# A change to a kernel

A Trainium2 kernel in Tile for eight cores. Each change is traced through the code before it is run; then its result is given, and at the end why.

## The inputs

From the reference program:

~~~python
kernel_name = 'mk_hybrid_d1_jaxref_r4_96247f'
~~~

The reference program's inputs, by name, type and shape, before any split over the cores:

~~~text
L0_attn_a_x: bfloat16 [16, 512, 256]
L0_attn_a_ln_gamma: bfloat16 [256]
L0_attn_a_ln_beta: bfloat16 [256]
L0_attn_a_Wq: bfloat16 [256, 256]
L0_attn_a_bq: bfloat16 [256]
L0_attn_a_Wk: bfloat16 [256, 256]
L0_attn_a_bk: bfloat16 [256]
L0_attn_a_Wv: bfloat16 [256, 256]
L0_attn_a_bv: bfloat16 [256]
L0_attn_a_Wo: bfloat16 [256, 256]
L0_attn_a_bo: bfloat16 [256]
L0_attn_b_Wq: bfloat16 [256, 256]
L0_attn_b_bq: bfloat16 [256]
L0_attn_b_Wk: bfloat16 [256, 256]
L0_attn_b_bk: bfloat16 [256]
L0_attn_b_Wv: bfloat16 [256, 256]
L0_attn_b_bv: bfloat16 [256]
L0_attn_b_Wo: bfloat16 [256, 256]
L0_attn_b_bo: bfloat16 [256]
L0_attn_b_pos_bias: bfloat16 [16, 1023]
L0_ffn_w_gate: bfloat16 [704, 256]
L0_ffn_w_up: bfloat16 [704, 256]
L0_ffn_w_down: bfloat16 [256, 704]
~~~

## The kernel

This version passes the check below. Parts that the changes do not touch are left out, as marked.

~~~python
import numpy as np
import ml_dtypes
import concourse.bass as bass
import concourse.tile as tile
from concourse import mybir
F32 = mybir.dt.float32
BF = mybir.dt.bfloat16
FP16 = mybir.dt.float16
U16 = mybir.dt.uint16
AF = mybir.ActivationFunctionType
ALU = mybir.AluOpType
AX = mybir.AxisListType
PSUM = bass.MemoryType.PSUM
D = 256
L = 512
H = 16
FF = 704
NB = FF // 16
EPS = 1e-5
NEG = -1.0e9
PFX_A = "L0_attn_a_"
PFX_B = "L0_attn_b_"
STAND_BETA = 0.05
MAGIC = 1.5 * 2.0**32
def input_shard_spec():
    return {"L0_attn_a_x": (("core_a", "core_b", "hbm"), None, None)}
def _bf(a):
    return np.asarray(a, np.float32).astype(ml_dtypes.bfloat16)
# ... lines 29 to 39 left out
        for cc in range(2):
# ... lines 41 to 70 left out
def load_consts(k):
# ... lines 72 to 75 left out
    for group, names in (("c0", first), ("c1", later)):
        arr = np.concatenate([cs[n] for n in names], axis=1)
        d = nc.inline_tensor(arr, name="cst_" + group)
        t = cp.tile(list(arr.shape), BF, name=group)
# ... lines 80 to 85 left out
    for n in ("rope", "small"):
        d = nc.inline_tensor(cs[n], name="cst_" + n)
        t = cp.tile(list(cs[n].shape), F32, name=n)
# ... lines 89 to 97 left out
def mm_tile(k, shape, dt, name):
    return k.pmm.tile(shape, dt, name=name, tag="mm")
def row_to_col(k, dst_ap, row_ap):
    nc = k.nc
    n = row_ap.shape[1] // 128
    ps = mm_tile(k, [128, n], F32, "r2c")
    for i in range(n):
        nc.tensor.matmul(
            ps[:, i : i + 1], lhsT=row_ap[:, i * 128 : (i + 1) * 128], rhs=k.ones[0:1, 0:1], start=True, stop=True
        )
    nc.vector.tensor_copy(dst_ap, ps[:, :])
def prep_a(k, ins):
    nc, cp, sp = k.nc, k.const, k.prep
    k.wA = {}
    for n in ("Wq", "Wk", "Wv"):
        k.wA[n] = cp.tile([128, 2, D], BF, name="wA_" + n)
    k.brow = sp.tile([1, 8, 128], BF, name="browA", tag="browA")
    k.bvA = cp.tile([1, D], BF, name="bvA")
    k.gam = cp.tile([128, D], BF, name="gam")
    k.bet = cp.tile([128, D], BF, name="bet")
    def ld_w(n):
        nc.sync.dma_start(out=k.wA[n][:], in_=ins[PFX_A + n][:, :].rearrange("(k p) o -> p k o", p=128))
    def ld_row(dst, n):
        nc.sync.dma_start(out=dst, in_=ins[PFX_A + n][:].rearrange("(a f) -> a f", a=1))
    def ld_bcast(dst, n):
        src = ins[PFX_A + n][:]
        nc.scalar.dma_start(out=dst[:], in_=bass.AP(src.tensor, src.offset, [[0, 128], [1, D]]))
# ... lines 125 to 135 left out
def bias_a(k):
    nc = k.nc
    for n in ("Wq", "Wk"):
        t = k.wA[n]
        r = k.const.tile([128, 2, D], BF, name="wAr_" + n)
# ... lines 141 to 148 left out
    k.bA = k.const.tile([128, 8], F32, name="bA")
    row_to_col(k, k.bA[:], k.brow[:].rearrange("a c f -> a (c f)"))
def load_wo(k, ins):
    nc, cp, sp = k.nc, k.const, k.prep
    k.rawWo = wo = sp.tile([128, 4, D], BF, name="raw_Wo", tag="wopad")
    nc.gpsimd.memset(wo[:], 0.0)
    src = ins[PFX_A + "Wo"][:, :].rearrange("(c x u p d) o -> x p d c u o", c=2, x=2, u=2, p=2)
    for r in range(4):
        for c in range(2):
            nc.sync.dma_start(out=wo[32 * r : 32 * r + 16, 2 * c : 2 * c + 2, :], in_=src[r // 2, r % 2][:, c])
    k.rowboA = sp.tile([1, D], BF, name="rowboA")
    nc.sync.dma_start(out=k.rowboA[:], in_=ins[PFX_A + "bo"][:].rearrange("(a f) -> a f", a=1))
def prep_wo(k):
    nc, cp, wo = k.nc, k.const, k.rawWo
    k.woA = cp.tile([128, 4, D], BF, name="woA")
    for q in range(4):
        nc.gpsimd.tensor_copy(k.woA[:, q, :].rearrange("p (t b) -> p t b", t=16), wo[:, q, :].rearrange("p (b t) -> p t b", t=16))
    k.boA = perm_row(k, "A", k.rowboA[:])
    yield 0.0, 0.0, 2.5
def perm_row(k, tagn, row):
    out = k.const.tile([1, D], BF, name="bo" + tagn)
    k.nc.vector.tensor_copy(out[:].rearrange("a (t b) -> a t b", t=16), row.rearrange("a (b t) -> a t b", t=16))
    return out
def load_b(k, ins):
    nc, cp, sp = k.nc, k.const, k.prep
    k.rawB = {}
    for n in ("Wq", "Wk", "Wv", "Wo"):
        t = sp.tile([128, 2, D], BF, name="rawB_" + n)
# ... lines 177 to 183 left out
    k.rowsB = sp.tile([1, 3 * D], BF, name="rowsB")
    for i, n in enumerate(("bq", "bk", "bo")):
        nc.sync.dma_start(out=k.rowsB[:, i * D : (i + 1) * D], in_=ins[PFX_B + n][:].rearrange("(a f) -> a f", a=1))
    k.bvB = cp.tile([1, D], BF, name="bvB")
# ... lines 188 to 190 left out
    for c in range(8):
        t = cp.tile([128, 960], BF, name=f"T{c}")
# ... lines 193 to 196 left out
def prep_b(k):
    nc, cp, sp = k.nc, k.const, k.prep
    k.wB = {}
    rows = k.rowsB
    prow = sp.tile([1, 4 * D], BF, name="prowB")
    nc.gpsimd.memset(prow[:], 0.0)
    for n in ("Wq", "Wk", "Wv", "Wo"):
        t = k.rawB[n]
        if n == "Wo":
            tp = sp.tile([128, 2, 512], BF, name="padB_" + n, tag="wopad")
            nc.gpsimd.memset(tp[:], 0.0)
            for o in range(2):
                nc.gpsimd.tensor_copy(
                    tp[:, o, :].rearrange("p (h e) -> p h e", e=32)[:, :, 0:16], t[:, o, :].rearrange("p (h e) -> p h e", e=16)
                )
            nk = 4
        else:
            tp = sp.tile([128, 2, D], BF, name="permB_" + n, tag="perm")
            for o in range(2):
                nc.gpsimd.tensor_copy(tp[:, o, :].rearrange("p (t b) -> p t b", t=16), t[:, o, :].rearrange("p (b t) -> p t b", t=16))
            nk = 2
        pad = n in ("Wq", "Wk")
        wt = cp.tile([128, nk, 512 if pad else D], BF, name="wB_" + n)
        if pad:
            nc.gpsimd.memset(wt[:], 0.0)
        yield 0.0, 0.0, 4.0
        ps = mm_tile(k, [128, nk, D], BF, "wBt")
        for kk in range(nk):
            for o in range(2):
                nc.tensor.transpose(ps[:, kk, o * 128 : (o + 1) * 128], tp[:, o, kk * 128 : (kk + 1) * 128], k.ident)
        if pad:
            for kk in range(2):
                nc.vector.tensor_copy(
                    wt[:, kk, :].rearrange("p (h e) -> p h e", e=32)[:, :, 0:16], ps[:, kk, :].rearrange("p (h e) -> p h e", e=16)
                )
        else:
            nc.vector.tensor_copy(wt[:], ps[:])
        k.wB[n] = wt
        yield 0.4, 0.6, 1.0
    for i, n in enumerate(("bq", "bk")):
        pv = prow[:, i * 512 : (i + 1) * 512].rearrange("a (h e) -> a h e", e=32)
        nc.vector.tensor_copy(pv[:, :, 0:16], rows[:, i * D : (i + 1) * D].rearrange("a (h e) -> a h e", e=16))
        if n == "bk":
            nc.vector.memset(pv[:, :, 16:17], 1.0)
    k.bB = cp.tile([128, 8], F32, name="bB")
    yield 0.0, 0.5, 1.0
    row_to_col(k, k.bB[:], prow[:, :])
    k.boB = perm_row(k, "B", rows[:, 2 * D : 3 * D])
    yield 0.4, 0.3, 0.0
def quant_w(k, src, P, C, N, nm):
# ... lines 247 to 249 left out
    ab = sp.tile([P, C, N], BF, name="qab" + nm)
    v.tensor_scalar(ab[:].bitcast(U16), src[:].bitcast(U16), 0x7FFF, None, ALU.bitwise_and)
    sc = sp.tile([P, C, nb], F32, name="qsc" + nm)
    v.tensor_reduce(sc[:], ab[:].rearrange("p c (b t) -> p c b t", t=16), AX.X, ALU.max)
    v.tensor_scalar(sc[:], sc[:], 1.0 / 6.0, 1e-12, ALU.mult, ALU.max)
    rs = sp.tile([P, C, nb], F32, name="qrs" + nm)
# ... lines 256 to 258 left out
    xs = sp.tile([P, C, N], FP16, name="qxs" + nm)
    out = sp.tile([P, C, N], BF, name="qout" + nm)
# ... lines 261 to 278 left out
def load_ffn(k, ins):
    nc, sp = k.nc, k.prep
    pid = nc.sync.partition_id()
    k.rawgu = sp.tile([88, 2, D], BF, name="raw_gu")
    for w, n in enumerate(("gate", "up")):
        src = ins["L0_ffn_w_" + n][:, :].rearrange("(b c tt) f -> c tt b f", c=8, tt=2)
        for tt in range(2):
            nc.sync.dma_start(out=k.rawgu[tt * 44 : (tt + 1) * 44, w, :], in_=src[bass.ds(pid, 1), tt])
    k.rawd = sp.tile([32, 1, FF], BF, name="raw_d")
    src = ins["L0_ffn_w_down"][:, :].rearrange("(b c tt) f -> c tt b f", c=8, tt=2)
    for tt in range(2):
        nc.sync.dma_start(out=k.rawd[tt * 16 : (tt + 1) * 16, 0, :], in_=src[bass.ds(pid, 1), tt])
def prep_ffn(k):
    nc, cp, sp = k.nc, k.const, k.prep
    mine = sp.tile([128, 544], BF, name="wmine")
    nc.gpsimd.memset(mine[:, 512:544], 0.0)
    qgu = quant_w(k, k.rawgu, 88, 2, D, "gu")
    yield 0.0, 3.5, 0.0
    qd = quant_w(k, k.rawd, 32, 1, FF, "d")
    yield 0.0, 3.5, 0.8
    ps = mm_tile(k, [128, 544], BF, "wt")
    for w in range(2):
        for kk in range(2):
            o = w * 176 + kk * 88
            nc.tensor.transpose(ps[:, o : o + 88], qgu[:, w, kk * 128 : (kk + 1) * 128], k.ident[0:88, 0:88])
    for c in range(6):
        n = 128 if c < 5 else 64
        nc.tensor.transpose(ps[0:n, 352 + 32 * c : 384 + 32 * c], qd[:, 0, c * 128 : c * 128 + n], k.ident[0:32, 0:32])
    nc.scalar.copy(mine[:, 0:512], ps[:, 0:512])
    nc.scalar.copy(mine[0:64, 512:544], ps[0:64, 512:544])
    yield 0.6, 0.0, 1.0
    k.wall = cp.tile([128, 8, 544], BF, name="wall")
    share_weights(k, mine)
    yield 0.0, 0.0, 0.0
def share_weights(k, mine):
    with k.tc.collective(replica_groups=[list(range(8))], shared_outs=[k.wall[:]], sems=1) as cc:
        (recv,) = cc.sems
        inc = cc.remote_dma_broadcast_einops(k.wall[:], mine[:], remote_sem=recv, repeat="R p f -> S p R f")
        cc.wait_inc(recv, inc, acquire=[k.wall[:]])
def w_gu(k, w, kk, n0):
    o = w * 176 + kk * 88
    return k.wall[:, n0 // 88 : n0 // 88 + 4, o : o + 88]
def w_down(k, c, n):
    return k.wall[0:n, :, 352 + 32 * c : 384 + 32 * c]
def ln_stats(k, tiles):
    nc = k.nc
    n = len(tiles)
    st = k.sm.tile([128, n, 6], F32, name="bnst")
    mv = k.sm.tile([128, n, 2], F32, name="bnmv")
# ... lines 328 to 330 left out
    ve = k.sm.tile([128, n], F32, name="bnve")
    rstd = k.sm.tile([128, n], F32, name="bnrs")
    nc.gpsimd.tensor_scalar(ve[:], mv[:, :, 1], EPS, None, ALU.add)
    nc.gpsimd.tensor_tensor(rstd[:], ve[:], k.mhalf[:, 0:n], ALU.pow)
    return mv, rstd
def transpose_in(k, src, xt, n0, eng):
    nc = k.nc
    n = src.shape[1]
    ps = mm_tile(k, [128, 2, n * 128], BF, "tin")
    for i in range(n):
        for kk in range(2):
            nc.tensor.transpose(ps[:, kk, i * 128 : (i + 1) * 128], src[:, i, kk * 128 : (kk + 1) * 128], k.ident)
    dst = xt[:, :, n0 * 128 : (n0 + n) * 128]
    if eng == "act":
        nc.scalar.copy(dst, ps[:])
    else:
        nc.vector.tensor_copy(dst, ps[:])
def proj(k, xt, w, ch, name):
    nc = k.nc
    ps = mm_tile(k, [128, L], F32, name)
    for kk in range(2):
        nc.tensor.matmul(ps[:], lhsT=w[:, kk, ch * 128 : (ch + 1) * 128], rhs=xt[:, kk, :], start=kk == 0, stop=kk == 1)
    return ps
def proj_v(k, xt, wv, bv, vp):
    nc = k.nc
    for j in range(0, 4, 2):
        ps = mm_tile(k, [128, 2, D], F32, "pv")
        for jj in range(2):
            for kk in range(2):
                nc.tensor.matmul(
                    ps[:, jj, :],
                    lhsT=xt[:, kk, (j + jj) * 128 : (j + jj + 1) * 128],
                    rhs=wv[:, kk, :],
                    start=kk == 0,
                    stop=False,
                )
            nc.tensor.matmul(ps[:, jj, :], lhsT=k.ones[0:1, 0:128], rhs=bv[:], start=False, stop=True)
        nc.vector.tensor_copy(
            vp[:, j : j + 2, :].rearrange("p j (h e) -> p j h e", e=32)[:, :, :, 0:16],
            ps[:].rearrange("p j (h e) -> p j h e", e=16),
        )
def qk_a(k, st, add):
    nc = k.nc
    xt = st.xt
    q = k.work.tile([128, 2, L], BF, name="qA", tag="q")
    kt = k.work.tile([128, 4, 2, L], BF, name="kA", tag="k")
    kv = [kt[:, p] for p in range(4)]
    st.q, st.kv = q, kv
    for ch in range(2):
        for i, n in enumerate(("Wq", "Wk")):
            p0 = proj(k, xt, k.wA[n], ch, "p0")
            t1 = k.work.tile([128, L], F32, name="rt1", tag="rt1")
            nc.vector.scalar_tensor_tensor(t1[:], p0[:], k.bA[:, 4 * i + ch : 4 * i + ch + 1], k.cosT, ALU.add, ALU.mult)
            p1 = proj(k, xt, k.wA[n + "r"], ch, "p1")
            t2 = k.work.tile([128, L], F32, name="rt2", tag="rt2")
# ... lines 386 to 388 left out
            else:
                kr = k.work.tile([128, L], BF, name="kr", tag="kr")
                add.tensor_tensor(kr[:], t1[:], t2[:], ALU.add)
                for p in range(4):
                    nc.vector.tensor_scalar(kv[p][:, ch, :], kr[:], k.mA[p], None, ALU.mult)
            yield 0.9, 1.4, 0.0
def qk_b(k, st):
    nc = k.nc
    xt = st.xt
    q = k.work.tile([128, 4, L], BF, name="qB", tag="q")
    kt = k.work.tile([128, 2, 4, L], BF, name="kB", tag="k")
    for c in range(4):
        p0 = mm_tile(k, [128, L], F32, "p0")
        for kk in range(2):
            nc.tensor.matmul(
                p0[:], lhsT=k.wB["Wq"][:, kk, c * 128 : (c + 1) * 128], rhs=xt[:, kk, :], start=kk == 0, stop=False, skip_group_check=True
            )
        sq = k.work.tile([128, L], BF, name="sq", tag="rt1")
        nc.scalar.activation(sq[:], p0[:], AF.Square, bias=k.bB[:, c : c + 1])
        p1 = proj(k, xt, k.wB["Wk"], c, "p1")
        kr = k.work.tile([128, L], BF, name="kr", tag="kr")
        nc.scalar.activation(kr[:], p1[:], AF.Identity, bias=k.bB[:, 4 + c : 5 + c])
        for p in range(2):
            nc.vector.tensor_scalar(kt[:, p, c, :], kr[:], k.mB[p], None, ALU.mult)
        yield 0.9, 0.0, 0.6
        nc.tensor.matmul(p0[:], lhsT=k.blk, rhs=sq[:], start=False, stop=True, skip_group_check=True)
        nc.vector.tensor_scalar(q[:, c, :], p0[:], k.bB[:, c : c + 1], 0.25, ALU.add, ALU.mult)
        yield 0.3, 0.4, 0.0
    st.q, st.kv = q, [kt[:, p] for p in range(2)]
HL = L // 2
FRONT_DVE = 4.0
def scores(k, kind, st, s, ch, jb, ih, i0, quad, p):
# ... lines 421 to 426 left out
    for c in range(2):
        for x in range(2):
            rows = slice(64 * x, 64 * x + 64)
            nc.tensor.matmul(
                s[64 * c : 64 * c + 64, x, i0:HL],
                lhsT=kc[rows, jb * 128 + 64 * c : jb * 128 + 64 * c + 64],
                rhs=qc[rows, q0 + i0 : q0 + HL],
                start=True,
                stop=kind == "A" and jb // 2 != ih,
                tile_position=(64 * x, 64 * c),
            )
    if kind == "A" and jb // 2 != ih:
        return
    for c in range(2):
        for x in range(2):
# ... lines 442 to 444 left out
            else:
                x0 = 448 - 128 * jb - 64 * c + q0
                lhsT, rhs, w = k.j64[rows, :], k.T[2 * (2 * ch + quad) + p][rows, x0 : x0 + HL], HL
            nc.tensor.matmul(
                s[64 * c : 64 * c + 64, x, i0 : i0 + w], lhsT=lhsT, rhs=rhs, start=False, stop=True, tile_position=(64 * x, 64 * c)
            )
def attention(k, kind, st, vp, ih):
    nc = k.nc
    nj = 2 * ih + 2 if kind == "A" else 4
    ob = k.work.tile([128, 4, HL], BF, name="ob", tag="ob")
    def pv(o, pt, ch, jb, i0):
        for quad in range(2):
            for r in range(4):
                h = ch * 8 + (4 * (r // 2) + 2 * quad + r % 2 if kind == "A" else 4 * quad + r)
                nc.tensor.matmul(
                    o[32 * r : 32 * r + 32, quad, i0:HL],
                    lhsT=vp[:, jb, 32 * h : 32 * h + 32],
                    rhs=pt[:, 4 * quad + r, i0:HL],
                    start=(jb == 0 and quad == 0),
                    stop=(jb == nj - 1 and quad == 1),
                    tile_position=(0, 32 * r),
                    skip_group_check=True,
                )
        if jb == nj - 1:
            nc.scalar.copy(ob[:, 2 * ch : 2 * ch + 2, :], o[:])
            if ch == 1:
                st.done[ih] = ob
    for ch in range(2):
        o = k.po.tile([128, 2, HL], F32, name="o")
        for jb in range(nj):
            i0 = max(0, jb * 128 - ih * HL) if kind == "A" else 0
            pt = k.ppool.tile([128, 8, HL], BF, name="pt")
            for quad in range(2):
                s = k.ps.tile([128, 2, 2, HL], F32, name="s")
                for p in range(2):
                    scores(k, kind, st, s[:, :, p, :], ch, jb, ih, i0, quad, p)
                nc.scalar.activation(
                    pt[:, 4 * quad : 4 * quad + 4, i0:HL],
                    s[:].rearrange("m x p f -> m (x p) f")[:, :, i0:HL],
                    AF.Exp,
                    scale=0.25 if kind == "A" else 1.0,
                )
                if quad == 0 and k.pvq:
                    k.pvq.pop(0)()
                if quad == 1:
                    k.pvq.append(lambda o=o, pt=pt, c=ch, j=jb, z=i0: pv(o, pt, c, j, z))
                yield
def safe_attention(k, kind, st, vp, ih):
    nc = k.nc
    ob = k.work.tile([128, 4, HL], BF, name="ob", tag="ob")
    scale = 0.25 if kind == "A" else 1.0
    for ch in range(2):
        o = k.po.tile([128, 2, HL], F32, name="o")
        for b in range(8):
# ... lines 499 to 507 left out
            for i in range(2):
# ... lines 509 to 511 left out
                s = k.ps.tile([128, 2, 2, HL], F32, name="s")[:, 0].rearrange("m p f -> m (p f)")[:, 0:nk]
                nc.tensor.matmul(
                    s, lhsT=qc[rows, q0 : q0 + 128], rhs=kc[rows, 0:nk], start=True, stop=False, tile_position=(64 * x, 0)
                )
                for kb in range(nk // 64 - 2 if kind == "A" else 0, nk // 64):
# ... lines 517 to 519 left out
                    else:
                        x0 = 448 - 64 * kb + q0
                        lhsT, rhs = k.T[2 * (2 * ch + quad) + p][rows, x0 : x0 + 128], k.j64[rows, :]
                    nc.tensor.matmul(
                        s[:, 64 * kb : 64 * kb + 64],
                        lhsT=lhsT,
                        rhs=rhs,
                        start=False,
                        stop=kb == nk // 64 - 1,
                        tile_position=(64 * x, 0),
                    )
                mx = k.sm.tile([128, 1], F32, name="smx")
                nc.vector.reduce_max(mx[:], s, AX.X)
                nc.vector.tensor_scalar(mx[:], mx[:], -scale, None, ALU.mult)
                pt = k.ppool.tile([128, 8, HL], BF, name="pt")
                ptf = pt[:].rearrange("p a f -> p (a f)")
                nc.scalar.activation(ptf[:, 0:nk], s, AF.Exp, scale=scale, bias=mx[:])
                tp = mm_tile(k, [128, L], BF, "spt")
                for jb in range(nj):
                    js = slice(128 * jb, 128 * jb + 128)
                    nc.tensor.transpose(tp[:, js], ptf[:, js], k.ident)
                nc.vector.tensor_copy(ptf[:, L : L + nk], tp[:, 0:nk])
                for jb in range(nj):
                    nc.tensor.matmul(
                        o[32 * r : 32 * r + 32, quad, 128 * i : 128 * i + 128],
                        lhsT=vp[:, jb, 32 * h : 32 * h + 32],
                        rhs=ptf[:, L + 128 * jb : L + 128 * jb + 128],
                        start=quad == 0 and i == 0 and jb == 0,
                        stop=quad == 1 and i == 1 and jb == nj - 1,
                        tile_position=(0, 32 * r),
                        skip_group_check=True,
                    )
        nc.scalar.copy(ob[:, 2 * ch : 2 * ch + 2, :], o[:])
    st.done[ih] = ob
def bad_count(k):
    nc = k.nc
    rd = k.rdall[:].rearrange("p a f -> p (a f)")
    cl = k.work.tile([128, 256], BF, name="rdcl", tag="rt1")
    nc.vector.tensor_scalar(cl[:], rd, 1e30, 1e-30, ALU.min, ALU.max)
    nc.vector.tensor_tensor(cl[:], cl[:], rd, ALU.not_equal)
    bad = k.sm.tile([128, 1], BF, name="bad")
    nc.vector.reduce_max(bad[:], cl[:], AX.X)
    ps = mm_tile(k, [1, 1], F32, "nbad")
    nc.tensor.matmul(ps[:], lhsT=bad[:], rhs=k.ones[:, 0:1], start=True, stop=True)
    n = k.sm.tile([1, 1], mybir.dt.int32, name="nbad")
    nc.vector.tensor_copy(n[:], ps[:])
    return nc.values_load(n[0:1, 0:1], min_val=0, max_val=128)
def flush(k):
    while k.pvq:
        k.pvq.pop(0)()
def epilogue(k, st, ih, wo, bo, res, dst, g, col):
    nc = k.nc
    while st.done[ih] is None:
        yield None
    ob = st.done[ih]
    den = mm_tile(k, [32, 128], F32, "den")
    n = 0
    for c in range(2):
        for q in range(4):
            nc.tensor.matmul(den[:], lhsT=k.dsel[:, c, q, :], rhs=ob[:, q, c * 128 : (c + 1) * 128], start=n == 0, stop=n == 7)
            n += 1
    strip = slice(32 * g, 32 * g + 32)
    rdb = k.rdall[strip, col, :]
    with nc.allow_low_precision("bf16 softmax normaliser"):
        nc.vector.reciprocal(rdb, den[:])
    yield 0.5, 0.9, 0.4
    on = k.work.tile([128, 4, HL], BF, name="on", tag="on")
    for ch in range(2):
        rb = mm_tile(k, [128, 2, HL], F32, "rb")
        for q in range(2):
            for c in range(2):
                nc.tensor.matmul(
                    rb[:, q, c * 128 : (c + 1) * 128], lhsT=k.sel[strip, 2 * ch + q, c, :], rhs=rdb, start=True, stop=True
                )
        nc.vector.tensor_tensor(on[:, 2 * ch : 2 * ch + 2, :], ob[:, 2 * ch : 2 * ch + 2, :], rb[:], ALU.mult)
    yield 0.5, 1.2, 0.3
    ps = mm_tile(k, [128, 2, D], F32, "op")
    for i in range(2):
        for q in range(4):
            nc.tensor.matmul(ps[:, i, :], lhsT=on[:, q, i * 128 : (i + 1) * 128], rhs=wo[:, q, :], start=q == 0, stop=False)
        nc.tensor.matmul(ps[:, i, :], lhsT=k.ones[0:1, 0:128], rhs=bo[:], start=False, stop=True)
    sl = slice(2 * ih, 2 * ih + 2)
    nc.vector.tensor_tensor(dst[:, sl, :], ps[:], res[:, sl, :], ALU.add)
    st.done[ih] = None
def pro_a(k, b, st, again=False):
    nc = k.nc
    xin = k.xin[b]
    g = nc.gpsimd
    sts = k.sm.tile([128, 4, 6], F32, name="bnst")
    mv = k.sm.tile([128, 4, 2], F32, name="bnmv")
    for i in range(4):
        nc.vector.bn_stats(sts[:, i, :], xin[:, i, :])
        nc.vector.bn_aggr(mv[:, i, :], sts[:, i, :])
    t = k.sm.tile([128, 4], F32, name="lt")
    r12 = k.sm.tile([128, 4], F32, name="lr12")
    g.tensor_scalar(t[:], mv[:, :, 1], 1.0 + EPS, EPS * EPS, ALU.mult, ALU.add)
    g.tensor_tensor(r12[:], t[:], k.mhalf, ALU.pow)
    xg = k.resid.tile([128, 4, D], F32, name="xgA", tag="r")
    xh = k.work.tile([128, 4, D], BF, name="xhA", tag="xh")
    for i in range(4):
        nc.vector.scalar_tensor_tensor(xg[:, i, :], xin[:, i, :], mv[:, i, 0:1], k.gam[:], ALU.subtract, ALU.mult)
    for i in range(4):
        nc.vector.scalar_tensor_tensor(xh[:, i, :], xg[:, i, :], r12[:, i : i + 1], k.bet[:], ALU.mult, ALU.add)
    yield 0.0, 5.0, 1.5
    if b == 1 or again:
        nc.gpsimd.memset(k.vp[b][:], 1.0)
    st.xt = k.work.tile([128, 2, L], BF, name="xtA", tag="xt")
    transpose_in(k, xh, st.xt, 0, "act")
    if b == 0 and not again:
        bias_a(k)
    yield 0.5, 0.0, 1.3
    qk = qk_a(k, st, nc.vector if b == 0 else g)
    yield next(qk)
    yield next(qk)
    proj_v(k, st.xt, k.wA["Wv"], k.bvA, k.vp[b])
    yield 1.0, 1.2, 0.2
    yield from qk
    ve = k.sm.tile([128, 4], F32, name="lve")
    rstd = k.sm.tile([128, 4], F32, name="lrs")
    r1 = k.sm.tile([128, 4], F32, name="lr1")
    nm = k.sm.tile([128, 4], F32, name="lnm")
    g.tensor_scalar(ve[:], mv[:, :, 1], EPS, None, ALU.add)
    g.tensor_tensor(rstd[:], ve[:], k.mhalf, ALU.pow)
    g.tensor_scalar(r1[:], rstd[:], 1.0, None, ALU.add)
    g.tensor_tensor(nm[:], mv[:, :, 0], rstd[:], ALU.mult)
    g.tensor_scalar(nm[:], nm[:], -1.0, None, ALU.mult)
    st.res = k.resid.tile([128, 4, D], F32, name="resA", tag="r")
    for i in range(4):
        g.tensor_scalar(
            st.res[:, i, :].rearrange("p (t b) -> p t b", t=16),
            xin[:, i, :].rearrange("p (b t) -> p t b", t=16),
            r1[:, i : i + 1],
            nm[:, i : i + 1],
            ALU.mult,
            ALU.add,
        )
def ln_perm(k, x, ih, nm):
    nc = k.nc
    mv, rstd = ln_stats(k, [x[:, 2 * ih + i, :] for i in range(2)])
    xh = k.work.tile([128, 2, D], BF, name="xh" + nm, tag="xh" + nm)
    for i in range(2):
        nc.vector.tensor_scalar(xh[:, i, :], x[:, 2 * ih + i, :], mv[:, i, 0:1], rstd[:, i : i + 1], ALU.subtract, ALU.mult)
    return xh
def pro_b(k, b, st):
    while not st.x2done[0] or not hasattr(k, "boB"):
        yield None
    st.xt = k.work.tile([128, 2, L], BF, name="xtB", tag="xt")
    for ih in range(2):
        while not st.x2done[ih]:
            yield None
        xh = ln_perm(k, st.x2, ih, "B")
        yield 0.0, 1.5, 1.6
        transpose_in(k, xh, st.xt, 2 * ih, "dve")
        yield 0.25, 0.3, 0.4
    yield from qk_b(k, st)
    proj_v(k, st.xt, k.wB["Wv"], k.bvB, k.vp[b])
    yield 1.0, 1.2, 0.0
def quant_act(k, src, n, width, nm, post=1.0):
    nc = k.nc
    nb = width // 16
    qp = k.qpool
    def v4(t):
        return t.rearrange("p n (t b) -> p n t b", t=16)
    def bc(t):
        return t[:].unsqueeze(2).to_broadcast([128, n, 16, nb])
    sc = qp.tile([128, n, nb], F32, name="sc" + nm)
    nc.vector.tensor_reduce(sc[:], v4(src).rearrange("p n t b -> p n b t"), AX.X, ALU.max, apply_absolute_value=True)
    nc.vector.tensor_scalar(sc[:], sc[:], 2.0**14 / 6.0, 1e-12 * 2.0**14 / post, ALU.mult, ALU.max)
    rsb = qp.tile([128, n, nb], BF, name="rsb" + nm)
    with nc.allow_low_precision("block scale"):
        nc.vector.reciprocal(rsb[:], sc[:])
    scb = qp.tile([128, n, nb], BF, name="scb" + nm)
    nc.gpsimd.tensor_scalar(scb[:], sc[:], post, None, ALU.mult)
    xs = src.bitcast(FP16)
    nc.vector.tensor_tensor(v4(xs), v4(src), bc(rsb), ALU.mult)
    nc.vector.tensor_scalar(src.bitcast(U16), src.bitcast(U16), MAGIC, MAGIC, ALU.add, ALU.subtract)
    xq = qp.tile([128, n, width], BF, name="xq" + nm)
    nc.vector.tensor_tensor(v4(xq[:]), v4(xs), bc(scb), ALU.mult)
    return xq
def ffn_front(k, x, ih):
    return quant_act(k, ln_perm(k, x, ih, "F")[:], 2, D, "x")
def ffn_gen(k, x, ih, emit):
    xq = ffn_front(k, x, ih)
    yield 0.7, FRONT_DVE, 2.0
    yield from ffn_back(k, xq, ih, emit)
def ffn_back(k, xq, ih, emit, tail=False):
    nc = k.nc
    while not hasattr(k, "wall"):
        yield None
    xt = k.work.tile([128, 2, HL], BF, name="xtF", tag="xtf")
    transpose_in(k, xq, xt, 0, "act" if tail else "dve")
    yield 0.25, 0.0 if tail else 0.35, 0.6
    hts = []
    hq = [None, None]
    def down_in(ii):
        ps = mm_tile(k, [128, 6, 128], BF, "ht")
        for c in range(6):
            n = 128 if c < 5 else 64
            nc.tensor.transpose(ps[0:n, c, :], hq[ii][:, 0, c * 128 : c * 128 + n], k.ident)
        ht = k.work.tile([128, 6, 128], BF, name="htT", tag="ht", bufs=4)
        nc.scalar.copy(ht[:, 0:5, :], ps[:, 0:5, :])
        nc.scalar.copy(ht[0:64, 5, :], ps[0:64, 5, :])
        hts.append(ht)
    def down(ii):
        d = mm_tile(k, [128, D], F32, "dn")
        for c in range(6):
            n = 128 if c < 5 else 64
            nc.tensor.matmul(d[:], lhsT=hts[ii][0:n, c, :], rhs=w_down(k, c, n), start=c == 0, stop=c == 5)
        emit(2 * ih + ii, d)
    for ii in range(2):
        h = k.qpool.tile([128, 1, FF], BF, name="h", bufs=3)
        for n0 in range(0, FF, 352):
            if tail:
                g = k.ps.tile([128, 2, 2, HL], F32, name="s")[:, 0].rearrange("m p f -> m (p f)")[:, 0:352]
            else:
                g = mm_tile(k, [128, 352], F32, "g")[:, :]
            u = mm_tile(k, [128, 352], F32, "u")[:, :]
            for w, ps in ((0, g), (1, u)):
                for kk in range(2):
                    nc.tensor.matmul(
                        ps, lhsT=xt[:, kk, ii * 128 : (ii + 1) * 128], rhs=w_gu(k, w, kk, n0), start=kk == 0, stop=kk == 1
                    )
            if tail:
                sg = k.work.tile([128, 352], BF, name="sgt", tag="sg")
                nc.scalar.activation(sg[:], g, AF.Silu)
            else:
                th = k.work.tile([128, 352], F32, name="th", tag="th")
                nc.scalar.activation(th[:], g, AF.Tanh, scale=0.5)
                sg = k.work.tile([128, 352], F32, name="sg", tag="sg")
                nc.vector.scalar_tensor_tensor(sg[:], th[:], 1.0, g, ALU.add, ALU.mult)
            nc.vector.tensor_tensor(h[:, 0, n0 : n0 + 352], sg[:], u, ALU.mult)
            if n0 == 0:
                yield 0.65, 0.5 if tail else 0.9, 0.0
        hq[ii] = quant_act(k, h[:], 1, FF, "h", post=1.0 if tail else 0.5)
        yield 0.65, 3.2, 0.8
    for ii in range(2):
        down_in(ii)
        yield 0.4, 0.0, 0.8
    for ii in range(2):
        down(ii)
        yield 0.7, 0.35, 0.0
def run(gen):
    for _ in gen:
        pass
def chain(*gens):
    for g in gens:
        yield from g
def kernel(tc, ins, outs):
    nc = tc.nc
# ... lines 769 to 771 left out
    with (
        tc.tile_pool(name="const", bufs=1) as k.const,
        tc.tile_pool(name="prep", bufs=1) as k.prep,
        tc.tile_pool(name="sm", bufs=3) as k.sm,
        tc.tile_pool(name="work", bufs=2) as k.work,
        tc.tile_pool(name="resid", bufs=5) as k.resid,
        tc.tile_pool(name="ppool", bufs=3) as k.ppool,
        tc.tile_pool(name="qpool", bufs=2) as k.qpool,
        tc.tile_pool(name="ps", bufs=2, space=PSUM) as k.ps,
        tc.tile_pool(name="po", bufs=1, space=PSUM) as k.po,
        tc.tile_pool(name="pmm", bufs=3, space=PSUM) as k.pmm,
    ):
        with tc.block(schedule_with_timeline_sim=True):
# ... lines 785 to 787 left out
            for b in range(2):
                k.xin.append(k.const.tile([128, 4, D], BF, name=f"xin{b}"))
            load_consts(k)
            k.vp = [k.const.tile([128, 4, 512], BF, name=f"vp{b}") for b in range(2)]
            nc.gpsimd.memset(k.vp[0][:], 1.0)
            def ld_x(b):
                nc.sync.dma_start(out=k.xin[b][:], in_=x[b].rearrange("(i p) f -> p i f", p=128))
            ld_x(0)
            prep_a(k, ins)
            ld_x(1)
            load_ffn(k, ins)
            load_wo(k, ins)
            load_b(k, ins)
            obf = k.const.tile([128, 8, D], BF, name="obf")
            st = [Ctx(), Ctx()]
            for b, s_ in enumerate(st):
                s_.b, s_.done, s_.x2done = b, [None, None], [False, False]
            k.rdall = k.const.tile([128, 2, 128], BF, name="rdall")
            def stage(s, name):
                t = k.resid.tile([128, 4, D], F32, name=name, tag="r")
                setattr(s, name, t)
                return t
            def epi_a(s, ih):
                while not hasattr(k, "boA"):
                    yield None
                if ih == 0:
                    stage(s, "x1")
                yield from epilogue(k, s, ih, k.woA, k.boA, s.res, s.x1, 2 * s.b + ih, 0)
            def epi_b(s, ih):
                if ih == 0 and not hasattr(s, "x3"):
                    stage(s, "x3")
                yield from epilogue(k, s, ih, k.wB["Wo"], k.boB, s.x2, s.x3, 2 * s.b + ih, 1)
            def ffn1(s, ih):
                if ih == 0:
                    stage(s, "x2")
                def emit(i, d):
                    nc.vector.tensor_tensor(s.x2[:, i, :], d[:], s.x1[:, i, :], ALU.add)
                yield from ffn_gen(k, s.x1, ih, emit)
                s.x2done[ih] = True
            def ffn2(s, ih):
                def emit(i, d):
                    nc.vector.tensor_tensor(
                        obf[:, 4 * s.b + i, :].rearrange("p (b t) -> p t b", t=16),
                        d[:].rearrange("p (t b) -> p t b", t=16),
                        s.x3[:, i, :].rearrange("p (t b) -> p t b", t=16),
                        ALU.add,
                    )
                if s.b == 1 and ih == 1:
                    yield from ffn_back(k, s.xq, ih, emit, True)
                else:
                    yield from ffn_gen(k, s.x3, ih, emit)
            def tail_front():
                yield from epi_b(st[1], 1)
                st[1].xq = ffn_front(k, st[1].x3, 1)
            def att(kind, b, ih):
                return attention(k, kind, st[b], k.vp[b], ih)
            def rescue():
                for b in range(2):
                    s = Ctx()
                    s.b, s.done, s.x2done = b, [None, None], [False, False]
                    if b == 1:
                        s.x3 = st[1].x3
                    run(pro_a(k, b, s, True))
                    for ih in range(2):
                        safe_attention(k, "A", s, k.vp[b], ih)
                        run(epi_a(s, ih))
                        run(ffn1(s, ih))
                    run(pro_b(k, b, s))
                    for ih in range(2):
                        safe_attention(k, "B", s, k.vp[b], ih)
                        run(epi_b(s, ih))
                        if b == 0 or ih == 0:
                            run(ffn2(s, ih))
                        else:
                            nc.vector.tensor_copy(st[1].xq[:], ffn_front(k, s.x3, ih)[:])
            def half(epi, ffn, b, ih):
                return chain(epi(st[b], ih), ffn(st[b], ih))
            fa = [[Stream(half(epi_a, ffn1, b, ih), True, 600 - 200 * ih) for ih in range(2)] for b in range(2)]
            fb = [[Stream(half(epi_b, ffn2, b, ih), True, 200 - 200 * ih) for ih in range(2)] for b in range(2)]
            fb[1][1] = Stream(tail_front(), True, 0)
            pb = [Stream(pro_b(k, b, st[b]), False, 800) for b in range(2)]
            prep = Stream(prep_ffn(k), False, 300)
            prepb = Stream(prep_b(k))
            pa1 = Stream(pro_a(k, 1, st[1]))
            first, a00 = pro_a(k, 0, st[0]), att("A", 0, 0)
            with tc.manual_schedule():
                for _ in range(4):
                    next(first)
                tc.no_sync_barrier()
            run(prep_wo(k))
            with tc.manual_schedule(engines={mybir.EngineType.PE, mybir.EngineType.Pool}):
                next(first)
                next(a00)
                next(a00)
                run(first)
            sched = Sched(
                k,
                [
# ... lines 886 to 893 left out
                ],
                [pa1, prep, *fa[0], prepb, pb[0], *fa[1], pb[1], *fb[0], *fb[1]],
            )
            sched.run()
            flush(k)
            sched.finish(fb[0] + fb[1])
            bad = bad_count(k)
        with tc.If(bad > 0):
            rescue()
        gather(k, outs, obf, lambda: run(ffn2(st[1], 1)))
class Stream:
    def __init__(self, gen, limited=False, boost=0):
        self.gen, self.limited, self.boost = gen, limited, boost
        self.ready, self.done = 0.0, False
class Sched:
    MAIN_PE, MAIN_ACT = 0.65, 0.96
    def __init__(self, k, mains, streams):
        self.k, self.mains, self.streams = k, mains, streams
        self.pe = self.dve = self.act = 0.0
    def eligible(self):
        out, limited = [], 0
        for s in self.streams:
            if s.done:
                continue
            if s.limited:
                limited += 1
                if limited > 2:
                    continue
            out.append(s)
        return out
    def step(self, s):
        self.pe = max(self.pe, s.ready)
        try:
            with self.k.tc.high_priority(offset=s.boost):
                r = next(s.gen)
        except StopIteration:
            s.done = True
            return True
        if r is None:
            s.ready = self.pe + 0.5
            return False
        pe, dve, extra = r
        self.pe += pe
        if dve:
            self.dve = max(self.pe, self.dve) + dve
            s.ready = self.dve + extra
        else:
            s.ready = self.pe + extra
        return True
    def finish(self, needs):
        idle = 0
        while not all(s.done for s in needs):
            s = min(self.eligible(), key=lambda s: s.ready)
            idle = 0 if self.step(s) else idle + 1
            assert idle < 100, "streams blocked"
    def run(self):
        for main, needs in self.mains:
            self.finish(needs)
            for _ in main:
                self.pe = max(self.pe + self.MAIN_PE, self.act - self.MAIN_ACT)
                self.act = max(self.act, self.pe) + self.MAIN_ACT
                for s in self.eligible():
                    if s.ready <= self.pe:
                        self.step(s)
def gather(k, outs, obf, last):
    nc, tc = k.nc, k.tc
    o = outs[0][:, :, :].rearrange("a (i p) f -> (a i) p f", p=128).rearrange("(r i) p f -> r p i f", r=8)
    spans = ((0, 6), (6, 8))
    every = [nc.dram_tensor(f"every{n}", [128, 8, (b - a) * D], BF) for n, (a, b) in enumerate(spans)]
    def send(cc, n, sem):
        a, b = spans[n]
        mine = obf[:, a:b, :].rearrange("p i f -> p (i f)")
        return cc.remote_dma_broadcast_einops(every[n][:, :, :], mine, remote_sem=sem, repeat="R p f -> S p R f")
    def store(n):
        a, b = spans[n]
        for r in range(8):
            eng = nc.sync if r % 2 == 0 else nc.scalar
            eng.dma_start(out=o[r, :, a:b, :], in_=every[n][:, r, :].rearrange("p (i f) -> p i f", f=D))
    with tc.collective(replica_groups=[list(range(8))], shared_outs=[e[:, :, :] for e in every], sems=2) as cc:
        s0, s1 = cc.sems
        inc0 = send(cc, 0, s0)
        last()
        cc.wait_inc(s0, inc0, acquire=[every[0][:, :, :]])
        store(0)
        inc1 = send(cc, 1, s1)
        cc.wait_inc(s1, inc1, acquire=[every[1][:, :, :]])
        store(1)
~~~

## The check

Each version is built for the chip and then run in the instruction-level simulator with its race detector on. The run must end, and the outputs must be finite and agree with the reference within bounds. A version can fail by a data race, a semaphore race, a deadlock, NaN or inf, wrong values, a read of memory that it has not written, or a refusal by the build. The simulator fills memory that was never written with NaN and refuses most reads of bytes that still belong to an earlier tile. Tile gives a tile its slot at its first write; tiles of one tag take their slots in the order in which the code first writes them, while other ready work may be reordered; a deadlock over slots is found when the kernel is built.

## Change 1, to the kernel above

~~~diff
--- before.py
+++ after.py
@@ -567,7 +567,7 @@
 def flush(k):
     while k.pvq:
         k.pvq.pop(0)()
-def epilogue(k, st, ih, wo, bo, res, dst, g, col):
+def normalisers(k, st, ih, g, col):
     nc = k.nc
     while st.done[ih] is None:
         yield None
@@ -578,11 +578,14 @@
         for q in range(4):
             nc.tensor.matmul(den[:], lhsT=k.dsel[:, c, q, :], rhs=ob[:, q, c * 128 : (c + 1) * 128], start=n == 0, stop=n == 7)
             n += 1
+    with nc.allow_low_precision("bf16 softmax normaliser"):
+        nc.vector.reciprocal(k.rdall[32 * g : 32 * g + 32, col, :], den[:])
+    yield 0.5, 0.9, 0.4
+def epilogue(k, st, ih, wo, bo, res, dst, g, col):
+    nc = k.nc
+    ob = st.done[ih]
     strip = slice(32 * g, 32 * g + 32)
     rdb = k.rdall[strip, col, :]
-    with nc.allow_low_precision("bf16 softmax normaliser"):
-        nc.vector.reciprocal(rdb, den[:])
-    yield 0.5, 0.9, 0.4
     on = k.work.tile([128, 4, HL], BF, name="on", tag="on")
     for ch in range(2):
         rb = mm_tile(k, [128, 2, HL], F32, "rb")
@@ -693,7 +696,7 @@
     xs = src.bitcast(FP16)
     nc.vector.tensor_tensor(v4(xs), v4(src), bc(rsb), ALU.mult)
     nc.vector.tensor_scalar(src.bitcast(U16), src.bitcast(U16), MAGIC, MAGIC, ALU.add, ALU.subtract)
-    xq = qp.tile([128, n, width], BF, name="xq" + nm)
+    xq = qp.tile([128, n, width], BF, name="xq" + nm, bufs=4)
     nc.vector.tensor_tensor(v4(xq[:]), v4(xs), bc(scb), ALU.mult)
     return xq
 def ffn_front(k, x, ih):
@@ -701,31 +704,16 @@
 def ffn_gen(k, x, ih, emit):
     xq = ffn_front(k, x, ih)
     yield 0.7, FRONT_DVE, 2.0
-    yield from ffn_back(k, xq, ih, emit)
-def ffn_back(k, xq, ih, emit, tail=False):
+    hq = []
+    yield from ffn_mid(k, xq, hq)
+    yield from ffn_out(k, hq, ih, emit)
+def ffn_mid(k, xq, hq, tail=False):
     nc = k.nc
     while not hasattr(k, "wall"):
         yield None
     xt = k.work.tile([128, 2, HL], BF, name="xtF", tag="xtf")
     transpose_in(k, xq, xt, 0, "act" if tail else "dve")
     yield 0.25, 0.0 if tail else 0.35, 0.6
-    hts = []
-    hq = [None, None]
-    def down_in(ii):
-        ps = mm_tile(k, [128, 6, 128], BF, "ht")
-        for c in range(6):
-            n = 128 if c < 5 else 64
-            nc.tensor.transpose(ps[0:n, c, :], hq[ii][:, 0, c * 128 : c * 128 + n], k.ident)
-        ht = k.work.tile([128, 6, 128], BF, name="htT", tag="ht", bufs=4)
-        nc.scalar.copy(ht[:, 0:5, :], ps[:, 0:5, :])
-        nc.scalar.copy(ht[0:64, 5, :], ps[0:64, 5, :])
-        hts.append(ht)
-    def down(ii):
-        d = mm_tile(k, [128, D], F32, "dn")
-        for c in range(6):
-            n = 128 if c < 5 else 64
-            nc.tensor.matmul(d[:], lhsT=hts[ii][0:n, c, :], rhs=w_down(k, c, n), start=c == 0, stop=c == 5)
-        emit(2 * ih + ii, d)
     for ii in range(2):
         h = k.qpool.tile([128, 1, FF], BF, name="h", bufs=3)
         for n0 in range(0, FF, 352):
@@ -750,8 +738,26 @@
             nc.vector.tensor_tensor(h[:, 0, n0 : n0 + 352], sg[:], u, ALU.mult)
             if n0 == 0:
                 yield 0.65, 0.5 if tail else 0.9, 0.0
-        hq[ii] = quant_act(k, h[:], 1, FF, "h", post=1.0 if tail else 0.5)
+        hq.append(quant_act(k, h[:], 1, FF, "h", post=1.0 if tail else 0.5))
         yield 0.65, 3.2, 0.8
+def ffn_out(k, hq, ih, emit):
+    nc = k.nc
+    hts = []
+    def down_in(ii):
+        ps = mm_tile(k, [128, 6, 128], BF, "ht")
+        for c in range(6):
+            n = 128 if c < 5 else 64
+            nc.tensor.transpose(ps[0:n, c, :], hq[ii][:, 0, c * 128 : c * 128 + n], k.ident)
+        ht = k.work.tile([128, 6, 128], BF, name="htT", tag="ht", bufs=4)
+        nc.scalar.copy(ht[:, 0:5, :], ps[:, 0:5, :])
+        nc.scalar.copy(ht[0:64, 5, :], ps[0:64, 5, :])
+        hts.append(ht)
+    def down(ii):
+        d = mm_tile(k, [128, D], F32, "dn")
+        for c in range(6):
+            n = 128 if c < 5 else 64
+            nc.tensor.matmul(d[:], lhsT=hts[ii][0:n, c, :], rhs=w_down(k, c, n), start=c == 0, stop=c == 5)
+        emit(2 * ih + ii, d)
     for ii in range(2):
         down_in(ii)
         yield 0.4, 0.0, 0.8
@@ -801,7 +807,7 @@
             obf = k.const.tile([128, 8, D], BF, name="obf")
             st = [Ctx(), Ctx()]
             for b, s_ in enumerate(st):
-                s_.b, s_.done, s_.x2done = b, [None, None], [False, False]
+                s_.b, s_.done, s_.x2done, s_.hq = b, [None, None], [False, False], [[], []]
             k.rdall = k.const.tile([128, 2, 128], BF, name="rdall")
             def stage(s, name):
                 t = k.resid.tile([128, 4, D], F32, name=name, tag="r")
@@ -812,19 +818,22 @@
                     yield None
                 if ih == 0:
                     stage(s, "x1")
+                yield from normalisers(k, s, ih, 2 * s.b + ih, 0)
                 yield from epilogue(k, s, ih, k.woA, k.boA, s.res, s.x1, 2 * s.b + ih, 0)
+            def norm_b(s, ih):
+                yield from normalisers(k, s, ih, 2 * s.b + ih, 1)
             def epi_b(s, ih):
                 if ih == 0 and not hasattr(s, "x3"):
                     stage(s, "x3")
                 yield from epilogue(k, s, ih, k.wB["Wo"], k.boB, s.x2, s.x3, 2 * s.b + ih, 1)
             def ffn1(s, ih):
-                if ih == 0:
+                if ih == 0 and not hasattr(s, "x2"):
                     stage(s, "x2")
                 def emit(i, d):
                     nc.vector.tensor_tensor(s.x2[:, i, :], d[:], s.x1[:, i, :], ALU.add)
                 yield from ffn_gen(k, s.x1, ih, emit)
                 s.x2done[ih] = True
-            def ffn2(s, ih):
+            def emit2(s):
                 def emit(i, d):
                     nc.vector.tensor_tensor(
                         obf[:, 4 * s.b + i, :].rearrange("p (b t) -> p t b", t=16),
@@ -832,21 +841,21 @@
                         s.x3[:, i, :].rearrange("p (t b) -> p t b", t=16),
                         ALU.add,
                     )
-                if s.b == 1 and ih == 1:
-                    yield from ffn_back(k, s.xq, ih, emit, True)
-                else:
-                    yield from ffn_gen(k, s.x3, ih, emit)
-            def tail_front():
-                yield from epi_b(st[1], 1)
-                st[1].xq = ffn_front(k, st[1].x3, 1)
+                return emit
+            def ffn2_mid(s, ih, tail=False):
+                xq = ffn_front(k, s.x3, ih)
+                yield 0.7, FRONT_DVE, 2.0
+                yield from ffn_mid(k, xq, s.hq[ih], tail)
+            def ffn2_out(s, ih):
+                yield from ffn_out(k, s.hq[ih], ih, emit2(s))
             def att(kind, b, ih):
                 return attention(k, kind, st[b], k.vp[b], ih)
             def rescue():
                 for b in range(2):
                     s = Ctx()
-                    s.b, s.done, s.x2done = b, [None, None], [False, False]
+                    s.b, s.done, s.x2done, s.hq = b, [None, None], [False, False], [[], []]
                     if b == 1:
-                        s.x3 = st[1].x3
+                        s.x2, s.x3 = st[1].x2, st[1].x3
                     run(pro_a(k, b, s, True))
                     for ih in range(2):
                         safe_attention(k, "A", s, k.vp[b], ih)
@@ -855,16 +864,22 @@
                     run(pro_b(k, b, s))
                     for ih in range(2):
                         safe_attention(k, "B", s, k.vp[b], ih)
+                        run(norm_b(s, ih))
+                        if b == 1 and ih == 1:
+                            nc.vector.tensor_copy(st[1].done[1][:], s.done[1][:])
+                            continue
                         run(epi_b(s, ih))
-                        if b == 0 or ih == 0:
-                            run(ffn2(s, ih))
+                        run(ffn2_mid(s, ih))
+                        if b == 0:
+                            run(ffn2_out(s, ih))
                         else:
-                            nc.vector.tensor_copy(st[1].xq[:], ffn_front(k, s.x3, ih)[:])
-            def half(epi, ffn, b, ih):
-                return chain(epi(st[b], ih), ffn(st[b], ih))
-            fa = [[Stream(half(epi_a, ffn1, b, ih), True, 600 - 200 * ih) for ih in range(2)] for b in range(2)]
-            fb = [[Stream(half(epi_b, ffn2, b, ih), True, 200 - 200 * ih) for ih in range(2)] for b in range(2)]
-            fb[1][1] = Stream(tail_front(), True, 0)
+                            for ii in range(2):
+                                nc.vector.tensor_copy(st[1].hq[0][ii][:], s.hq[0][ii][:])
+            def second(s, ih):
+                return chain(norm_b(s, ih), epi_b(s, ih), ffn2_mid(s, ih))
+            fa = [[Stream(chain(epi_a(st[b], ih), ffn1(st[b], ih)), True, 600 - 200 * ih) for ih in range(2)] for b in range(2)]
+            fb = [[Stream(chain(second(st[b], ih), ffn2_out(st[b], ih)), True, 200) for ih in range(2)] for b in range(2)]
+            fb[1] = [Stream(second(st[1], 0), True, 200), Stream(norm_b(st[1], 1), True, 400)]
             pb = [Stream(pro_b(k, b, st[b]), False, 800) for b in range(2)]
             prep = Stream(prep_ffn(k), False, 300)
             prepb = Stream(prep_b(k))
@@ -900,7 +915,10 @@
             bad = bad_count(k)
         with tc.If(bad > 0):
             rescue()
-        gather(k, outs, obf, lambda: run(ffn2(st[1], 1)))
+        out10 = Stream(ffn2_out(st[1], 0))
+        out11 = Stream(chain(epi_b(st[1], 1), ffn2_mid(st[1], 1, True), ffn2_out(st[1], 1)))
+        rest = Sched(k, [], [out11, out10])
+        gather(k, outs, obf, lambda: rest.finish([out10]), lambda: rest.finish([out11]))
 class Stream:
     def __init__(self, gen, limited=False, boost=0):
         self.gen, self.limited, self.boost = gen, limited, boost
@@ -955,26 +973,29 @@
                 for s in self.eligible():
                     if s.ready <= self.pe:
                         self.step(s)
-def gather(k, outs, obf, last):
+def gather(k, outs, obf, *more):
     nc, tc = k.nc, k.tc
     o = outs[0][:, :, :].rearrange("a (i p) f -> (a i) p f", p=128).rearrange("(r i) p f -> r p i f", r=8)
-    spans = ((0, 6), (6, 8))
+    spans = ((0, 4), (4, 6), (6, 8))
     every = [nc.dram_tensor(f"every{n}", [128, 8, (b - a) * D], BF) for n, (a, b) in enumerate(spans)]
-    def send(cc, n, sem):
-        a, b = spans[n]
-        mine = obf[:, a:b, :].rearrange("p i f -> p (i f)")
-        return cc.remote_dma_broadcast_einops(every[n][:, :, :], mine, remote_sem=sem, repeat="R p f -> S p R f")
-    def store(n):
-        a, b = spans[n]
-        for r in range(8):
-            eng = nc.sync if r % 2 == 0 else nc.scalar
-            eng.dma_start(out=o[r, :, a:b, :], in_=every[n][:, r, :].rearrange("p (i f) -> p i f", f=D))
-    with tc.collective(replica_groups=[list(range(8))], shared_outs=[e[:, :, :] for e in every], sems=2) as cc:
-        s0, s1 = cc.sems
-        inc0 = send(cc, 0, s0)
-        last()
-        cc.wait_inc(s0, inc0, acquire=[every[0][:, :, :]])
-        store(0)
-        inc1 = send(cc, 1, s1)
-        cc.wait_inc(s1, inc1, acquire=[every[1][:, :, :]])
-        store(1)
+    with tc.collective(replica_groups=[list(range(8))], shared_outs=[e[:, :, :] for e in every], sems=3) as cc:
+        def send(n):
+            a, b = spans[n]
+            mine = obf[:, a:b, :].rearrange("p i f -> p (i f)")
+            return cc.remote_dma_broadcast_einops(every[n][:, :, :], mine, remote_sem=cc.sems[n], repeat="R p f -> S p R f")
+        def store(ns):
+            with tc.If(nc.partition_id() == 0):
+                for n in ns:
+                    a, b = spans[n]
+                    for r in range(8):
+                        eng = nc.scalar if n == 2 and r % 2 else nc.sync
+                        eng.dma_start(out=o[r, :, a:b, :], in_=every[n][:, r, :].rearrange("p (i f) -> p i f", f=D))
+        incs = [send(0)]
+        for n, fn in enumerate(more):
+            fn()
+            incs.append(send(n + 1))
+        for n in range(2):
+            cc.wait_inc(cc.sems[n], incs[n], acquire=[every[n][:, :, :]])
+        store((0, 1))
+        cc.wait_inc(cc.sems[2], incs[2], acquire=[every[2][:, :, :]])
+        store((2,))
~~~

### Trace

1. The diff in order.
- `normalisers` is cut out of `epilogue`: PSUM tag "mm" for `den`, and `k.rdall`.
- `xq` in `quant_act` gets `bufs=4` (tags xqx, xqh).
- `ffn_back` splits into `ffn_mid` (fills `hq`) and `ffn_out` (`ht`, `dn`, `emit`).
- Contexts gain `hq`; `norm_b`, `emit2`, `ffn2_mid` and `ffn2_out` appear; x2 is staged only if absent.
- `rescue` reuses `st[1].x2` and `x3`, and copies `done[1]` and `hq[0]` out.
- Streams: `fb[1]` becomes `second(st[1], 0)` and `norm_b(st[1], 1)`.
- After the If, a second `Sched` drives `out11` and `out10`.
- `gather`: three spans and three semaphores, all sends before the waits, stores under `tc.If(nc.partition_id() == 0)`.

2. Does `epilogue` find its operands? `normalisers` waits on `st.done[ih] is None`, runs the 8 `den` matmuls (n = 0 starts, n = 7 stops) and writes `k.rdall[32*g:32*g+32, col, :]`. `epilogue` reads `ob = st.done[ih]`, which only its own last line clears. `epi_a` runs the two in order, and `second` does the same. For (1,1), `norm_b` runs in the block and `epi_b` in `out11`; nothing between them sets `done[1]` to None. The strip is 96:128, column 1, on both sides.

3. Can `norm_b` take an A tile for a B tile? `fb[1][1]` tests `st[1].done[1]`. It is eligible only with at most one earlier limited stream unfinished. If that were `fa[1][1]`, `fb[1][0]` would already have finished, which needs B attention and so `pro_b`, which waits for `x2done[1]`, set at the end of `fa[1][1]`. That is contradictory, so the A tile is gone by then.

4. `bad_count` reads all of `rdall`. `sched.finish(fb[0] + fb[1])` includes `norm_b(st[1], 1)`, so with the A strips, all 4 strips × 2 columns are written first. The reciprocal is still within `allow_low_precision`.

5. x3 staging: it now follows `norm_b`. `fb[b][1]` needs `done[1]` of B attention, set after `done[0]`; does `epi_b(s, 0)` always precede? The main loops finish one half before the next, over many steps, while `fb[b][0]` comes earlier in the stream list. For b = 1, `fb[1][0]` is complete before `out11` exists, so `st[1].x3` is there.

6. xqh slots. `hq[0]` of `st[1]` holds 2 of 4 from `second(st[1], 0)` until `out10`. Could two further streams hold 2 each beside it? `eligible` admits two limited streams; with `fb[1][0]` active at most one earlier one is unfinished, and afterwards only that one plus `fb[1][1]`, which allocates no xq. The maximum is 4. In `rescue`, 2 slots remain; each FFN half takes two and releases them in `down_in`. At b = 1, ih = 0, the pair is copied to `st[1].hq[0]` and released. In the tail, `out11` takes two while `out10` holds two. Four suffice.

7. ob slots (2). `st[1].done[1]` holds one across the If. `rescue` runs serially: each `safe_attention` needs one and its `epilogue` releases it before the next. The last is read by `normalisers` and copied into `st[1].done[1]`, shape [128, 4, 256] both ways. One slot is enough.

8. Tag "r" (5). Held over the If are `st[1].x2` and `x3`, leaving 3. Rescue b = 0: xgA is released after `xh`; then resA, x1 and x2 occupy 3 through `epi_a` ih = 1; x3 follows once resA and x1 are free, with x2 still live. Rescue b = 1 needs only xgA, resA and x1, because `hasattr(s, "x2")` and `hasattr(s, "x3")` skip staging. The values follow too: x2 is rewritten by `ffn1` before `epi_b` reads it, and x3 rows 0 and 1 are rescued along with `hq[0]`.

9. Halving consistency: `second(st[1], 0)` runs `ffn_mid` with tail False, so post = 0.5 and the tanh form. `out11` uses tail True, Silu, post = 1.0. `hq` is appended in order ii = 0, 1, into `[]` lists that are fresh per context.

10. The tail `Sched`. Both streams are unlimited; `finish([out10])` steps whichever has the smaller `ready`, `out11` first. Each "mm" tile (`den`, `rb`, `op`, `ht`, `dn`, `u`) is written and read in one step, so no tile is held over a yield by one stream while the other needs it. `ht` has 4 slots for 2 + 2 tiles. If `out11` ended first, `eligible` still returns `out10`. `high_priority(offset=0)` is now entered outside `tc.block`; the printed lines show no rule against that.

11. Space: xqx grows by 2 × 1024 bytes and xqh by 2 × 1408 before padding, about 5 KiB. The constants are partly left out, so no total can be formed. PSUM is unchanged at 4 + 1 + 3 banks.

12. `gather`. Rows 0..3 go in send(0), written by b = 0 before the If or by `rescue`; 4..5 in send(1) after `out10`; 6..7 in send(2) after `out11`. Each send has its own `cc.sems[n]` and own `every[n]`, so no increment of one send can meet another's wait. The removed wait between sends guarded only `every[0]`; sends 1 and 2 touch other tensors. While send(0) reads `obf[:, 0:4]`, the tail writes rows 4..7, which are disjoint. Waits on 0 and 1 precede `store((0, 1))`, and the wait on 2 precedes `store((2,))`. The shared semaphore hazard the Trainium skill warns of for two DMAs in flight does not arise with one semaphore per send.

13. Who writes `outs`? Previously all eight cores stored all eight r blocks. Now only core 0 enters the If; seven cores leave their `outs[0]` untouched. Is that memory compared? `input_shard_spec` shards x alone, and no output spec is printed. Core 0 stores r = 0..7 over spans 0:4, 4:6 and 6:8, so its copy is complete. If every core's copy is compared, seven would hold NaN. The printed lines do not settle it, and this remains open.

14. The If sits inside the collective after each wait, with no sends or waits in it, so a core skipping it cannot hold up a peer. DMAs on sync and scalar only are ordinary loads and stores.

15. Weighing: slots, values, semaphores and the rescue path all close. The riskiest new access is the output written on core 0 alone; for core 0 it closes with `o[r, :, a:b, :]` over all r and spans. If the other copies count, the failure would be unwritten NaN output. The forecast is a pass, with that reservation.

Verdict before the run: it passes the check (chance of passing: 66 in 100).

### Result

The version passed the check.

## Why change 1 passed

A near version deadlocked:

~~~text
concourse.bass_interp.DeadlockException: Deadlock detected!
Tile s_5304 (needed by I-5305, InstMatmult from kernel.py::513) is waiting for a slot of tag 's' (without tag= or offset=, a tile's tag is its name) of pool 'ps' (bufs=2); all of that tag's slots are held by s_5268, s_5287.
Tile pt_5275 (needed by I-5276, InstActivation from kernel.py::536) is waiting for a slot of tag 'pt' (without tag= or offset=, a tile's tag is its name) of pool 'ppool' (bufs=3); all of that tag's slots are held by pt_5222, pt_5239, pt_5258.
[cut]
~~~

From that version to this one:

~~~diff
--- before.py
+++ after.py
@@ -697,5 +697,5 @@
     nc.vector.tensor_tensor(v4(xs), v4(src), bc(rsb), ALU.mult)
     nc.vector.tensor_scalar(src.bitcast(U16), src.bitcast(U16), MAGIC, MAGIC, ALU.add, ALU.subtract)
-    xq = qp.tile([128, n, width], BF, name="xq" + nm)
+    xq = qp.tile([128, n, width], BF, name="xq" + nm, bufs=4)
     nc.vector.tensor_tensor(v4(xq[:]), v4(xs), bc(scb), ALU.mult)
     return xq
~~~

The weak place is the `xqh` tag. `hq.append(quant_act(...))` now keeps both quantised halves of `st[1]`, ih = 0, alive past the main block: their last reader is `ffn_out`, run as `out10` after `with tc.If(bad > 0):`. Between lie the `rescue()` instructions, which the build must place whether or not they run. There `ffn1` for b = 0 already asks for two `xqh` slots per half, and for b = 1 `nc.vector.tensor_copy(st[1].hq[0][ii][:], s.hq[0][ii][:])` has old and new pairs live together in the order of the code, four tiles.

`bufs=4` supplies them. The pool default is `bufs=2`: both slots stay with `st[1].hq[0]`, whose release lies behind the If, so the first rescue half can never get one. The rule comes from the code and the stated slot behaviour: a slot is freed only after its tile's last access.

The near version shows it. It lacks only `bufs=4`, and the message names `s` and `pt` tiles of `safe_attention`, which only `rescue` calls. They are likely the queue backed up behind the missing `xqh` slot; the cut message does not print that tag. The build found the cycle, so no program resulted. On a chip this version is not run.

The trace in hindsight. The forecast was right. Step 6 decided it: two `xqh` slots stay with `st[1].hq[0]`, two serve each rescue half, and the b = 1 copy, in the order of the code, has all four live; the near version's deadlock bears out that two are too few, though not that four are needed. The list in step 10 is loose: the tail allocates no `den`, which `normalisers` makes earlier, and it does allocate `tin`, which the list leaves out; `tin` too is written and read in one step. Step 5 rested on the left-out list of mains for the order of `epi_b(s, 0)` before the second half, and step 10 closed `high_priority` outside `tc.block` on the absence of a rule; the build and the run settle both for this version. Step 11 formed no total, and the build accepted the added 2048 + 2816 = 4864 bytes. Step 13 left open whether the outputs of the seven cores that store nothing are compared; the pass shows that storing on core 0 alone satisfies this check.

To carry over. When a change keeps a pooled tile alive across a conditional block, count that tag's slots inside the block too, with the carried tiles still held, including any copy that needs old and new tiles at once.
